# A change to a kernel

A Trainium2 kernel in Tile. Each change is traced through the code before it is run; then its result is given, and at the end why.

## The inputs

From the reference program:

~~~python
kernel_name = 'mk_flamingo_gated_d1_seqx_r8_0289f3'
~~~

The reference program's inputs, by name, type and shape:

~~~text
x: float32 [32, 64, 512]
ctx_4096: float32 [32, 64, 512]
fside_Bx32xSxS2_0: float32 [32, 32, 64, 64]
mask_BxSxS2_bk0: bool [32, 64, 64]
g_xattn: float32 [1]
g_ffn: float32 [1]
L0_xattn_Wq: float32 [512, 4096]
L0_xattn_Wk: float32 [512, 4096]
L0_xattn_Wv: float32 [512, 4096]
L0_xattn_Wo: float32 [4096, 512]
L0_ffn_weight: float32 [512, 512]
L0_ffn_bias: float32 [512]
L0_ffn_lora_A: float32 [3, 16, 512]
L0_ffn_lora_B: float32 [3, 512, 16]
L0_ffn_lora_start_indices: int32 [4]
~~~

## The kernel

This version passes the check below. Lines that stand in the diff are not repeated here, as marked.

~~~python
import math
from contextlib import ExitStack
import concourse.bass as bass
import concourse.tile as tile
from concourse import mybir
from concourse.masks import make_identity
from concourse._compat import with_exitstack
F32 = mybir.dt.float32
F32R = mybir.dt.float32r
I32 = mybir.dt.int32
U8 = mybir.dt.uint8
AF = mybir.ActivationFunctionType
ALU = mybir.AluOpType
AX = mybir.AxisListType
P = 128
D = 512
KT = D // P
H = 32
S = 64
NB = 32
NPH = 2
# ... lines 22 to 66 stand in the diff
        nc.vector.bn_stats(stats, xt)
        nc.vector.bn_aggr(mv, stats)
    def ln_rstd(mv, nm, eng=None):
        eng = eng or nc.vector
        n = mv.shape[1]
        v = st.tile([P, n], F32, tag="v", name=f"v{nm}")
        eng.tensor_scalar(v, mv[:, :, 1], EPS, None, ALU.add)
        y = st.tile([P, n], F32, tag="y", name=f"y{nm}", bufs=3)
        eng.tensor_scalar(y.bitcast(I32), v.bitcast(I32), -0.5, float(0x5F3759DF), ALU.mult, ALU.add)
        eng.tensor_scalar(v, v, -0.5, None, ALU.mult)
        a = st.tile([P, n], F32, tag="a", name=f"a{nm}")
        for it in range(3):
            eng.tensor_tensor(a, y, y, ALU.mult)
# ... lines 80 to 300 stand in the diff
    nc.vector.tensor_scalar(pj4, pi, 4, 3, ALU.logical_shift_right, ALU.bitwise_and)
    target = const.tile([P, 1], F32, name="target")
    nc.vector.tensor_copy(target, pj4)
    nc.vector.tensor_scalar(target, target, 2.0, None, ALU.add)
    lastrow = const.tile([P, 1], F32, name="lastrow")
    nc.vector.tensor_copy(lastrow, pi)
    nc.vector.tensor_scalar(lastrow, lastrow, float(P - 1), None, ALU.is_equal)
    sti = const.tile([P, 4], I32, name="sti")
    nc.sync.dma_start(out=sti, in_=starts.partition_broadcast(P))
    stf = const.tile([P, 4], F32, name="stf")
    nc.vector.tensor_copy(stf, sti)
    bi = const.tile([P, NB], I32, name="bi")
    nc.gpsimd.iota(bi, pattern=[[1, NB]], base=0, channel_multiplier=0)
    bf = const.tile([P, NB], F32, name="bf")
    nc.vector.tensor_copy(bf, bi)
    cnt = const.tile([P, NB], F32, name="cnt")
    nc.vector.tensor_scalar(cnt, bf, stf[:, 0:1], None, ALU.is_ge)
    for j in range(1, 4):
# ... lines 319 to 482 stand in the diff
    import numpy as np
    import concourse.bacc as bacc
    from concourse.bass_utils import run_bass_kernel_spmd
# ... lines 486 to 491 stand in the diff
        "bias": C(A(fside_Bx32xSxS2_0).reshape(NPH, NT, 2, H, S, S).transpose(0, 3, 2, 4, 1, 5)
                  .reshape(NPH, H, P, NT * S)),
# ... lines 494 to 503 stand in the diff
        "lb": C(A(L0_ffn_lora_B).transpose(0, 2, 1).reshape(NL * R, D)),
        "starts": A(L0_ffn_lora_start_indices),
    }
    nc = bacc.Bacc("TRN2", target_bir_lowering=False, num_devices=1)
    args = [nc.dram_tensor(n, a.shape, mybir.dt.from_np(a.dtype), kind="ExternalInput").ap()
            for n, a in arrays.items()]
    args.append(nc.dram_tensor("out", (ntok // P, P, D), F32, kind="ExternalOutput").ap())
    with tile.TileContext(nc) as tc:
        flamingo_block(tc, *args)
    r = run_bass_kernel_spmd(nc, [arrays], core_ids=[0])
    return r.results[0]["out"].reshape(NB, S, D)
~~~

## The check

Each version is built for the chip and then run in the instruction-level simulator with its race detector on. The run must end, and the outputs must be finite and agree with the reference within bounds. A version can fail by a data race, a semaphore race, a deadlock, NaN or inf, wrong values, a read of memory that it has not written, or a refusal by the build. The simulator fills memory that was never written with NaN and refuses most reads of bytes that still belong to an earlier tile. Tile gives a tile its slot at its first write; tiles of one tag take their slots in the order in which the code first writes them, while other ready work may be reordered; a deadlock over slots is found when the kernel is built.

## Change 1, to the kernel above

~~~diff
--- before.py
+++ after.py
@@ -22,45 +22,49 @@
 TP = NB * S // NPH
 NCH = TP // 512
 NT = TP // P
-GV = 4
-GO = 2
+NPR = H // 2
+NG = H // 8
 R = 16
 NL = 3
 EPS = 1e-5
 BIG = 1e30
-NRAW = 8
 SCALE = 1.0 / math.sqrt(128.0)
+X_TAGS = [f"x{i}" for i in range(7)]
+Y_TAGS = [f"y{i}" for i in range(7)] + ["z0", "z1"]
+ORDER = ("p1", "p6", "p5", "p2", "p7", "p3", "p4")
 @with_exitstack
 def flamingo_block(ctx: ExitStack, tc: tile.TileContext, x, ctxT, bias, mask, gx, gf,
                    wq, wk, wv, wo, wffn, bffn, la, lb, starts, out):
     nc = tc.nc
     PS = bass.MemoryType.PSUM
     const = ctx.enter_context(tc.tile_pool(name="const", bufs=1))
-    acts = ctx.enter_context(tc.tile_pool(name="acts", bufs=1))
-    raws = ctx.enter_context(tc.tile_pool(name="raws", bufs=NRAW))
-    wpool = ctx.enter_context(tc.tile_pool(name="w", bufs=2))
-    wvp = ctx.enter_context(tc.tile_pool(name="wv", bufs=1))
-    att = ctx.enter_context(tc.tile_pool(name="att", bufs=1))
-    sm = ctx.enter_context(tc.tile_pool(name="sm", bufs=2))
+    slot = ctx.enter_context(tc.tile_pool(name="slot", bufs=1))
+    wbp = ctx.enter_context(tc.tile_pool(name="wb", bufs=10))
+    rwp = ctx.enter_context(tc.tile_pool(name="rw", bufs=1))
+    kqp = ctx.enter_context(tc.tile_pool(name="kq", bufs=2))
+    rows = ctx.enter_context(tc.tile_pool(name="rows", bufs=4))
     st = ctx.enter_context(tc.tile_pool(name="st", bufs=2))
     dram = ctx.enter_context(tc.tile_pool(name="dram", bufs=1, space=bass.MemoryType.DRAM))
-    pj = ctx.enter_context(tc.tile_pool(name="pj", bufs=4, space=PS))
-    pss = ctx.enter_context(tc.tile_pool(name="pss", bufs=2, space=PS))
-    psv = ctx.enter_context(tc.tile_pool(name="psv", bufs=2, space=PS))
+    psp = ctx.enter_context(tc.tile_pool(name="ps", bufs=8, space=PS))
     ident = const.tile([P, P], F32, name="ident")
     make_identity(nc, ident)
-    pt = const.tile([P, NT, P], F32, name="pt")
-    nc.gpsimd.memset(pt, 0.0)
     x1d = dram.tile([NT * P, D], F32, name="x1d")
-    def split(raw, hi, lo, lo_eng=None):
+    kd = [[dram.tile([P, 2, TP], F32, name=f"kd{p}_{n}") for n in range(NPR)] for p in range(NPH)]
+    vd = [[dram.tile([P, NT, 512], F32, name=f"vd{p}_{g}") for g in range(2 * NG)] for p in range(NPH)]
+    def big(tag, shape, dt, name):
+        return slot.tile(shape, dt, tag=tag, name=name)
+    def psum(name, shape=(P, 512)):
+        return psp.tile(list(shape), F32, tag="ps", name=name)
+    def split(raw, hi, lo, eng):
         nc.scalar.copy(hi, raw)
-        (lo_eng or nc.gpsimd).tensor_tensor(lo, raw, hi.bitcast(F32), ALU.subtract)
+        eng.tensor_tensor(lo, raw, hi.bitcast(F32), ALU.subtract)
     def mm3(ps, terms, start=True, stop=True):
         n = len(terms)
         i = 0
         for (ah, al), (bh, bl) in terms:
             for a, b in ((ah, bh), (ah, bl), (al, bh)):
-                nc.tensor.matmul(ps, a, b, start=start and i == 0, stop=stop and i == 3 * n - 1)
+                nc.tensor.matmul(ps, a, b, start=start and i == 0, stop=stop and i == 3 * n - 1,
+                                 skip_group_check=True)
                 i += 1
     def ln_moments(xt, mv, nm):
         stats = st.tile([P, 6], F32, tag="stats", name=f"stats{nm}")
@@ -80,221 +84,151 @@
             eng.tensor_tensor(a, a, v, ALU.mult)
             eng.tensor_scalar(a, a, 1.5, None, ALU.add)
             eng.tensor_tensor(y, y, a, ALU.mult)
-        return mv, y
-    def ln_stats(tiles, nm):
-        mv = st.tile([P, len(tiles), 2], F32, tag="mv", name=f"mv{nm}", bufs=3)
-        for t, xt in enumerate(tiles):
-            ln_moments(xt, mv[:, t, :], f"{nm}_{t}")
-        return ln_rstd(mv, nm)
-    def ln_apply(xt, stats, t, nm, keep=False):
-        mv, y = stats
-        xn = st.tile([P, D], F32, tag="xn", name=f"xn{nm}") if keep else xt
+        return y
+    def ln_apply(xn, xt, mv, y, t):
         nc.vector.tensor_scalar(xn, xt, mv[:, t, 0:1], y[:, t:t + 1], ALU.subtract, ALU.mult)
-        return xn
-    def transpose_split(xn, hi, lo, t, nm):
-        ps = pj.tile([P, KT, P], F32, tag="pj", name=f"tp{nm}")
+    def transposes(xn, nm):
+        ps = psum(f"tp{nm}", (P, KT, P))
         for kt in range(KT):
             nc.tensor.transpose(ps[:, kt, :], xn[:, kt * P:(kt + 1) * P], ident)
-        h = hi[:, :, t * P:(t + 1) * P]
-        nc.scalar.copy(h, ps)
-        nc.vector.tensor_tensor(lo[:, :, t * P:(t + 1) * P], ps, h.bitcast(F32), ALU.subtract)
-    def act_chunk(kind, c, nm):
-        hi = acts.tile([P, KT, 512], F32R, tag=f"{kind}h{c}", name=f"{kind}h{c}_{nm}")
-        lo = acts.tile([P, KT, 512], F32R, tag=f"{kind}l{c}", name=f"{kind}l{c}_{nm}")
-        return hi, lo
-    def load_row(src, nm):
-        xt = raws.tile([P, D], F32, tag="raw", name=nm)
-        nc.sync.dma_start(out=xt, in_=src)
-        return xt
-    def ctx_chunk(p, c, eng=None):
-        hi, lo = act_chunk("c", c, f"p{p}")
-        for kt in range(KT):
-            split(load_row(ctxT[p * NCH + c, kt], f"craw{p}_{c}_{kt}"), hi[:, kt, :], lo[:, kt, :], eng)
-        return hi, lo
-    def x_stats(p, c, tiles=None):
-        return ln_stats(tiles or [load_row(x[p * NT + c * 4 + t], f"xs{p}_{c}_{t}") for t in range(4)], f"x{p}_{c}")
-    def x_tile(p, stats, xs, t, tiles=None):
-        tt = p * NT + t
-        xt = tiles[t] if tiles else load_row(x[tt], f"xt{tt}")
-        xn = ln_apply(xt, stats[t // 4], t % 4, f"a{tt}")
-        transpose_split(xn, xs[t // 4][0], xs[t // 4][1], t % 4, f"a{tt}")
-    raw_of = {}
-    def fetch(key, src):
-        raw_of[key] = load_row(src, "raw" + "_".join(map(str, key)))
-    def fetch_step(n):
-        for key, src in plan(n):
-            fetch(key, src)
-    def plan(n):
-        h = n % H
-        todo = [(("wk", n), wk[h]), (("wq", n), wq[h])]
-        if n % 2 == 1:
-            todo += [(("wo", n - 1), wo[h - 1]), (("wo", n), wo[h])]
-        g = n // GV + 1
-        if g < NPH * H // GV or n % GV == 0:
-            for kt in {0: range(4) if n == 0 else (), 1: (0,), 2: (1, 2), 3: (3,)}[n % GV]:
-                gg = g if n else 0
-                todo.append((("wv", gg, kt), wv[gg % (H // GV), kt]))
-        return todo
-    wt = {}
-    def prep(key, eng=None):
-        raw = raw_of.pop(key)
-        kind = key[0]
-        nm = "_".join(map(str, key))
-        if kind == "wv":
-            if key[2] == 0:
-                wt[("wv", key[1])] = (wvp.tile([P, KT, 512], F32R, tag="wvh", name=f"{nm}h"),
-                                      wvp.tile([P, KT, 512], F32R, tag="wvl", name=f"{nm}l"))
-            hi, lo = wt[("wv", key[1])]
-            split(raw, hi[:, key[2], :], lo[:, key[2], :], eng)
-            return
-        shape = [P, 512] if kind == "wo" else [P, KT, P]
-        hi = wpool.tile(shape, F32R, tag=kind + "h", name=f"{nm}h")
-        lo = wpool.tile(shape, F32R, tag=kind + "l", name=f"{nm}l")
-        split(raw if kind == "wo" else raw.rearrange("p (k f) -> p k f", k=KT), hi, lo, eng)
-        wt[key] = hi, lo
-    def prep_step(n):
-        for key, src in plan(n):
-            prep(key)
+        return ps
+    def halves(nm):
+        return [rows.tile([P, 512], F32, tag="row", name=f"{nm}{kt}") for kt in range(2)]
+    def act_blocks(f, tags, nm, order=ORDER):
+        b11, b21, b12, b22 = [[f[j][:, 2 * i + kt, :] for kt in range(2)] for j in range(2) for i in range(2)]
+        out = {}
+        cnt = [0]
+        def make(q, raw):
+            t = big(tags[ORDER.index(q)], [P, 2, 2, 512], F32R, f"{nm}{q}")
+            for kt in range(2):
+                cnt[0] += 1
+                split(raw[kt], t[:, 0, kt], t[:, 1, kt], nc.gpsimd if cnt[0] % 3 == 0 else nc.vector)
+            out[q] = [(t[:, 0, kt], t[:, 1, kt]) for kt in range(2)]
+        def sub(o, a, b):
+            for kt in range(2):
+                nc.vector.tensor_tensor(o[kt], a[kt], b[kt], ALU.subtract)
+        t2 = None
+        raw = {"p1": b11, "p2": b21, "p3": b22, "p5": b11, "p7": b12, "p4": b21}
+        for q in order:
+            if q == "p6":
+                sub(b11, b12, b11)
+                sub(b12, b22, b12)
+                raw["p6"] = t2 = halves(f"{nm}t2_")
+                sub(t2, b22, b11)
+            if q == "p4":
+                sub(b21, b21, t2)
+            make(q, raw[q])
+        return out
+    def weight_blocks(raw, tile_of, nm, vec, lo_eng):
+        a11, a12, a21, a22 = raw
+        k = len(a11)
+        n = a11[0].shape[1] * k // 2
+        s2 = halves(f"{nm}s2_") if k == 2 else [rows.tile([P, 2 * n], F32, tag="row", name=f"{nm}s2")]
+        out = {}
+        def make(q, r):
+            t = tile_of(q, f"{nm}{q}")
+            for i in range(k):
+                w = 2 * n // k
+                split(r[i], t[:, 0, i * w:(i + 1) * w], t[:, 1, i * w:(i + 1) * w], lo_eng)
+            out[q] = [(t[:, 0, kt * n:(kt + 1) * n], t[:, 1, kt * n:(kt + 1) * n]) for kt in range(2)]
+        def op(o, a, b, f):
+            for i in range(k):
+                vec.tensor_tensor(o[i], a[i], b[i], f)
+        make("p1", a11)
+        op(a11, a11, a21, ALU.subtract)
+        op(s2, a22, a11, ALU.subtract)
+        make("p6", s2)
+        op(a21, a21, a22, ALU.add)
+        make("p5", a21)
+        make("p2", a12)
+        make("p7", a11)
+        op(a12, a12, s2, ALU.subtract)
+        make("p3", a12)
+        make("p4", a22)
+        return out
+    raw_of, wt = {}, {}
+    def fetch(kind, n, tag):
+        raw = rwp.tile([P, 4 * 256], F32, tag=tag, name=f"raw{kind}{n}")
+        nc.sync.dma_start(out=raw, in_={"k": wk, "q": wq, "o": wo}[kind][n % NPR])
+        raw_of[kind, n] = raw
+    def prep(kind, n):
+        raw = raw_of.pop((kind, n))
+        wt[kind, n] = weight_blocks(
+            [[raw[:, i * 256:(i + 1) * 256]] for i in range(4)],
+            lambda q, nm: wbp.tile([P, 2, 256], F32R, tag="wb", name=nm), f"w{kind}{n}", nc.vector, nc.gpsimd)
+    def fetch_v(p, g, raw):
+        for i in range(4):
+            nc.sync.dma_start(out=raw[i], in_=wv[g, i])
+        raw_of["v", p, g] = raw
+    def prep_v(p, g, rot):
+        wt["v", p, g] = weight_blocks(
+            [[r[:, i * 512:(i + 1) * 512] for i in range(2)] for r in raw_of.pop(("v", p, g))],
+            lambda q, nm: big(rot[(7 * g + ORDER.index(q)) % 9], [P, 2, 1024], F32R, nm),
+            f"wv{p}_{g}", nc.vector, nc.gpsimd)
+    def product(ps, q, w, a, sl, first):
+        if sl is None:
+            terms = [(w[q][kt], a[q][kt]) for kt in range(2)]
+        else:
+            terms = [(tuple(b[:, sl] for b in a[q][kt]), w[q][kt]) for kt in range(2)]
+        mm3(ps, terms, start=first)
+    def unit(w, a, sl, dst, nm, carry=(), last=()):
+        def add(o, i, ps):
+            nc.vector.tensor_tensor(o, ps, i, ALU.add)
+        px = psum(f"px{nm}")
+        product(px, "p1", w, a, sl, True)
+        nc.scalar.copy(dst[1, 0], px)
+        for f in carry:
+            f()
+        py = psum(f"py{nm}")
+        product(py, "p6", w, a, sl, True)
+        add(dst[0, 1], dst[1, 0], py)
+        pz = psum(f"pz{nm}")
+        product(pz, "p5", w, a, sl, True)
+        add(dst[1, 1], dst[1, 0], pz)
+        product(px, "p2", w, a, sl, False)
+        nc.scalar.copy(dst[0, 0], px)
+        product(py, "p7", w, a, sl, False)
+        add(dst[1, 1], dst[1, 1], py)
+        product(pz, "p3", w, a, sl, False)
+        add(dst[0, 1], dst[0, 1], pz)
+        for f in last:
+            f()
+        def end():
+            product(py, "p4", w, a, sl, False)
+            add(dst[1, 0], dst[1, 0], py)
+        return end
+    def k_dst(kt):
+        return {(i, j): kt[:, i, j * 512:(j + 1) * 512] for i in range(2) for j in range(2)}
     def load_mask(p):
         m8 = st.tile([P, 512], U8, tag="m8", name=f"m8{p}", bufs=1)
         nc.sync.dma_start(out=m8, in_=mask[p])
-        mf = raws.tile([P, NT, S], F32, tag="raw", name=f"mf{p}")
+        mf = rows.tile([P, NT, S], F32, tag="row", name=f"mf{p}")
         nc.vector.tensor_copy(mf.rearrange("p a b -> p (a b)"), m8)
         rv = const.tile([P, NT], F32, tag=f"rv{p}", name=f"rv{p}")
         nc.vector.tensor_reduce(rv, mf, AX.X, ALU.max)
+        nc.vector.tensor_scalar(rv, rv, tg["x"], None, ALU.mult)
         madd = const.tile([P, NT, S], F32, tag="madd", name=f"madd{p}")
         nc.vector.tensor_scalar(madd, mf, -1.0, BIG, ALU.add, ALU.mult)
         return madd, rv
-    def proj_T(w, xs, dst, nm, chunks=range(NCH)):
-        for c in chunks:
-            ps = pj.tile([P, 512], F32, tag="pj", name=f"p{nm}_{c}")
-            mm3(ps, [((w[0][:, kt, :], w[1][:, kt, :]), (xs[c][0][:, kt, :], xs[c][1][:, kt, :]))
-                     for kt in range(KT)])
-            nc.scalar.copy(dst[:, c * 512:(c + 1) * 512], ps)
-    def v_tile(w, cs, t, nm):
-        hi, lo = cs[t // 4]
-        sl = slice((t % 4) * P, (t % 4 + 1) * P)
-        ps = pj.tile([P, 512], F32, tag="pj", name=f"pv{nm}_{t}")
-        mm3(ps, [((hi[:, kt, sl], lo[:, kt, sl]), (w[0][:, kt, :], w[1][:, kt, :])) for kt in range(KT)])
-        return ps
-    def v_out(ps, t, nm):
-        vt = att.tile([P, 512], F32, tag=f"v{t}", name=f"v{nm}_{t}")
-        nc.scalar.copy(vt, ps)
-        return vt
-    def v_tiles(w, cs, ts, nm):
-        return [v_out(v_tile(w, cs, t, nm), t, nm) for t in ts]
-    def scores(qT, kT, nm):
-        ps = pss.tile([P, NT, S], F32, tag="pss", name=f"ps{nm}")
-        for t in range(NT):
-            for b in range(2):
-                tok = slice(t * P + b * S, t * P + (b + 1) * S)
-                nc.tensor.matmul(ps[b * S:(b + 1) * S, t, :], qT[:, tok], kT[:, tok], start=True, stop=True)
-        return ps
-    def load_bias(p, h, madd, nm):
-        braw = sm.tile([P, NT, S], F32, tag="braw", name=f"braw{nm}")
-        nc.sync.dma_start(out=braw.rearrange("p a b -> p (a b)"), in_=bias[p, h])
-        nc.gpsimd.tensor_tensor(braw, braw, madd, ALU.add)
-        return braw
-    def softmax(ps, braw, rv, pt, nm):
-        s = sm.tile([P, NT, S], F32, tag="s", name=f"s{nm}", bufs=1)
-        nc.vector.scalar_tensor_tensor(s, ps, SCALE, braw, ALU.mult, ALU.add)
-        mx = st.tile([P, NT], F32, tag="mx", name=f"mx{nm}")
-        nc.vector.tensor_reduce(mx, s, AX.X, ALU.max)
-        nc.vector.tensor_tensor(s, s, mx.unsqueeze(2).to_broadcast([P, NT, S]), ALU.subtract)
-        e = sm.tile([P, NT, S], F32, tag="e", name=f"e{nm}")
-        nc.scalar.activation(e, s, AF.Exp)
-        sums = st.tile([P, NT], F32, tag="sums", name=f"sums{nm}")
-        nc.vector.tensor_reduce(sums, e, AX.X, ALU.add)
-        r = st.tile([P, NT], F32, tag="r", name=f"r{nm}")
-        nc.vector.reciprocal(r, sums)
-        nc.vector.tensor_tensor(r, r, rv, ALU.mult)
-        nc.vector.tensor_tensor(e, e, r.unsqueeze(2).to_broadcast([P, NT, S]), ALU.mult)
-        for b in range(2):
-            for qi in range(2):
-                for ki in range(2):
-                    src = slice(b * 64 + qi * 32, b * 64 + qi * 32 + 32)
-                    dst = slice(b * 64 + ki * 32, b * 64 + ki * 32 + 32)
-                    nc.vector.transpose(pt[dst, :, src.start:src.stop], e[src, :, ki * 32:(ki + 1) * 32])
-    def pv(vs, hg, pt, nm):
-        hi = att.tile([P, TP], F32R, tag=f"ch", name=f"ch{nm}", bufs=2)
-        lo = att.tile([P, TP], F32R, tag=f"cl", name=f"cl{nm}", bufs=2)
-        for c in range(NCH):
-            ps = psv.tile([P, 512], F32, tag="psv", name=f"po{nm}_{c}")
-            for i in range(4):
-                t = c * 4 + i
-                nc.tensor.matmul(ps[:, i * P:(i + 1) * P], vs[t][:, hg * P:(hg + 1) * P], pt[:, t, :],
-                                 start=True, stop=True)
-            sl = slice(c * 512, (c + 1) * 512)
-            nc.scalar.copy(hi[:, sl], ps)
-            nc.vector.tensor_tensor(lo[:, sl], ps, hi[:, sl].bitcast(F32), ALU.subtract)
-        return hi, lo
-    acc = {}
-    def oproj(p, cs, ws, h, t, nm):
-        ps = pj.tile([P, 512], F32, tag="pj", name=f"pa{nm}_{t}")
-        sl = slice(t * P, (t + 1) * P)
-        mm3(ps, [((c[0][:, sl], c[1][:, sl]), w) for c, w in zip(cs, ws)])
-        if h == GO - 1:
-            acc[t] = att.tile([P, 512], F32, tag=f"acc{t}", name=f"acc{p}_{t}")
-            nc.vector.tensor_copy(acc[t], ps)
-        elif h < H - 1:
-            nc.vector.tensor_tensor(acc[t], ps, acc[t], ALU.add)
-        else:
-            nc.vector.scalar_tensor_tensor(acc[t], ps, tg["x"], acc[t], ALU.mult, ALU.add)
     mv2 = const.tile([P, NPH * NT, 2], F32, name="mv2")
-    def residual(p):
-        for t in range(NT):
-            xt = load_row(x[p * NT + t], f"xr{p}_{t}")
-            nc.vector.scalar_tensor_tensor(acc[t], acc[t], tg["x"], xt, ALU.mult, ALU.add)
-    pend = []
-    def o_pair():
-        if len(pend) < GO:
-            return
-        p, h = pend[-1][1:]
-        ws = [wt[("wo", p * H + h - 1)], wt[("wo", p * H + h)]]
-        for t in range(NT):
-            oproj(p, [q[0] for q in pend], ws, h, t, f"{p}_{h}")
-            if h == H - 1:
-                if p < NPH - 1:
-                    nc.sync.dma_start(out=x1d[t * P:(t + 1) * P, :], in_=acc[t])
-                if p == NPH - 1:
-                    ln_moments(acc[t], mv2[:, p * NT + t, :], f"r{p}_{t}")
-                    if t % 4 == 3:
-                        ffn_rstd(p * NCH + t // 4)
-        if h == H - 1 and p < NPH - 1:
-            for t in range(NT):
-                ln_moments(acc[t], mv2[:, p * NT + t, :], f"r{p}_{t}")
-        if h == H - 1 - GO:
-            residual(p)
-        pend.clear()
-    def pv_of(prev):
-        p, h, vs = prev
-        pend.append((pv(vs, h % GV, pt, f"{p}_{h}"), p, h))
-    NS = NPH * H
-    def qk_tiles(n):
-        return (att.tile([P, TP], F32, tag="kT", name=f"kT{n}"), att.tile([P, TP], F32, tag="qT", name=f"qT{n}"))
-    fetch(("wk", 0), wk[0])
-    prep(("wk", 0), nc.vector)
-    cs = [ctx_chunk(0, 0, nc.vector)]
-    for kt in range(KT):
-        fetch(("wv", 0, kt), wv[0, kt])
-    for kt in range(KT):
-        prep(("wv", 0, kt), nc.vector)
-    cs.append(ctx_chunk(0, 1))
-    x0 = []
-    for t in range(NT):
-        xt = att.tile([P, 512], F32, tag=f"acc{t}", name=f"x0_{t}")
-        nc.sync.dma_start(out=xt, in_=x[t])
-        x0.append(xt)
-    fetch(("wq", 0), wq[0])
-    prep(("wq", 0))
-    stats = [x_stats(0, c, x0[c * 4:(c + 1) * 4]) for c in range(NCH)]
     tg = {}
+    fetch("k", 0, "r0")
+    f = [big("f0", [P, KT, 512], F32, "c0_0"), big("f1", [P, KT, 512], F32, "c0_1")]
+    def load_ctx(p, f):
+        for j in range(2):
+            for kt in range(KT):
+                nc.sync.dma_start(out=f[j][:, kt, :], in_=ctxT[p * NCH + j, kt])
+    load_ctx(0, f)
+    fetch("k", 1, "r1")
     for nm, src in (("x", gx), ("f", gf)):
         raw = const.tile([P, 1], F32, name=f"g{nm}r")
         nc.sync.dma_start(out=raw, in_=src.partition_broadcast(P))
         t = const.tile([P, 1], F32, name=f"g{nm}t")
         nc.scalar.activation(t, raw, AF.Tanh)
         tg[nm] = t
+    prep("k", 0)
+    xc = act_blocks(f, X_TAGS, "c0", ("p1", "p2", "p6", "p5", "p7", "p3", "p4"))
+    prep("k", 1)
     pi = const.tile([P, 1], I32, name="pi")
     nc.gpsimd.iota(pi, pattern=[[0, 1]], base=0, channel_multiplier=1)
     pj4 = const.tile([P, 1], I32, name="pj4")
@@ -319,164 +253,311 @@
         nc.vector.scalar_tensor_tensor(cnt, bf, stf[:, j:j + 1], cnt, ALU.is_ge, ALU.add)
     amask = const.tile([P, NB], F32, name="amask")
     nc.vector.tensor_scalar(amask, cnt, target, lastrow, ALU.is_equal, ALU.add)
-    kT, qT = qk_tiles(0)
-    wv_t = wt[("wv", 0)]
-    xs = [act_chunk("x", c, "p0") for c in range(NCH)]
-    proj_T(wt[("wk", 0)], cs, kT, "k0", (0,))
-    vs = v_tiles(wv_t, cs, range(4), "0")
-    proj_T(wt[("wk", 0)], cs, kT, "k0", (1,))
-    madd, rv = load_mask(0)
-    braw = load_bias(0, 0, madd, "0")
-    for t in range(4, NT):
-        x_tile(0, stats, xs, 2 * t - 8, x0)
-        x_tile(0, stats, xs, 2 * t - 7, x0)
-        vs += v_tiles(wv_t, cs, (t,), "0")
-    fetch_step(1)
-    proj_T(wt[("wq", 0)], xs, qT, "q0")
-    prev = None
+    carry = []
+    def x_load(p, t):
+        xt = rows.tile([P, D], F32, tag="row", name=f"xt{p}_{t}")
+        nc.sync.dma_start(out=xt, in_=x[p * NT + t])
+        return xt
+    def x_norm(xt, p, t):
+        mv = st.tile([P, 1, 2], F32, tag="mv", name=f"mv{p}_{t}")
+        ln_moments(xt, mv[:, 0, :], f"x{p}_{t}")
+        ln_apply(xt, xt, mv, ln_rstd(mv, f"x{p}_{t}"), 0)
+    def x_turn(xt, f, p, t):
+        ps = transposes(xt, f"x{p}_{t}")
+        nc.scalar.copy(f[t // 4][:, :, (t % 4) * P:(t % 4 + 1) * P], ps)
+    def stage_a(p, xc, rot):
+        f = [big(f"f{j}", [P, KT, 512], F32, f"xf{p}_{j}") for j in range(2)]
+        xts = {}
+        for n in range(NPR):
+            g = p * NPR + n
+            kt = kqp.tile([P, 2, TP], F32, tag="kq", name=f"kT{g}")
+            carry[:] = [unit(wt.pop(("k", g)), xc, None, k_dst(kt), f"k{g}", tuple(carry))]
+            def store(kt=kt, n=n):
+                for i in range(2):
+                    nc.sync.dma_start(out=kd[p][n][:, i, :], in_=kt[:, i, :])
+            carry.append(store)
+            if n + 1 < NPR and ("k", g + 1) in raw_of:
+                prep("k", g + 1)
+            if n + 2 < NPR:
+                fetch("k", g + 2, f"r{n % 2}")
+            if n == 1:
+                t7 = big(rot[7], [P, 2, 1024], F32, f"wvr{p}_0a")
+                t8 = big(rot[8], [P, 2, 1024], F32, f"wvr{p}_0b")
+                fetch_v(p, 0, [t7[:, 0], t7[:, 1], t8[:, 0], t8[:, 1]])
+            if n == 8:
+                prep_v(p, 0, rot)
+            if 3 <= n < 13 and n % 2 == 1:
+                for t in (n - 5, n - 4):
+                    if t >= 0:
+                        x_turn(xts[t], f, p, t)
+                for t in (n - 3, n - 2):
+                    if t < NT:
+                        xts[t] = x_load(p, t)
+                        x_norm(xts[t], p, t)
+        for g in range(NG):
+            if g + 1 < NG:
+                fetch_v(p, g + 1, [rwp.tile([P, 1024], F32, tag=f"r{i}", name=f"wvr{p}_{g + 1}_{i}") for i in range(4)])
+            for t in range(4):
+                vt = kqp.tile([P, 4, 512], F32, tag="kq", name=f"vt{p}_{g}_{t}")
+                dst = {(i, j): vt[:, i * 2 + j, :] for i in range(2) for j in range(2)}
+                carry[:] = [unit(wt["v", p, g], xc, slice(t * P, (t + 1) * P), dst, f"v{p}_{g}_{t}", tuple(carry))]
+                def store(vt=vt, g=g, t=t):
+                    for i in range(2):
+                        for j in range(2):
+                            nc.sync.dma_start(out=vd[p][2 * g + i][:, j * 4 + t, :], in_=vt[:, i * 2 + j, :])
+                carry.append(store)
+                if t == 1:
+                    if g + 1 < NG:
+                        prep_v(p, g + 1, rot)
+                    else:
+                        xq = act_blocks(f, [rot[(7 * NG + i) % 9] for i in range(7)], f"x{p}")
+            if g == NG - 1:
+                fetch("q", p * NPR, "r0")
+                fetch("q", p * NPR + 1, "r1")
+                prep("q", p * NPR)
+        return xq
+    def stage_b(p, xq, free, tail):
+        madd, rv = load_mask(p)
+        acc_t = [big(free[i], [P, 4, 512], F32, f"acc{p}_{i}") for i in range(2)]
+        acc = [acc_t[t // 4][:, t % 4, :] for t in range(NT)]
+        ch = big(free[2], [P, 2, TP], F32R, f"ch{p}")
+        cl = big(free[3], [P, 2, TP], F32R, f"cl{p}")
+        pt = big(free[4], [P, 2, NT, P], F32, f"pt{p}")
+        sm = big(free[8], [P, 4, NT, S], F32, f"sm{p}")
+        nc.gpsimd.memset(pt, 0.0)
+        def acc_load():
+            for t in range(NT):
+                nc.sync.dma_start(out=acc[t], in_=x[p * NT + t])
+        vq = {}
+        def load_v(q):
+            vq[q] = [big(free[5 + c], [P, 4, 512], F32, f"v{p}_{q}_{c}") for c in range(2)]
+            for c in range(2):
+                nc.sync.dma_start(out=vq[q][c], in_=vd[p][q][:, c * 4:(c + 1) * 4, :])
+        kts = {}
+        def load_k(n):
+            kts[n] = kqp.tile([P, 2, TP], F32, tag="kq", name=f"kB{p}_{n}")
+            nc.sync.dma_start(out=kts[n], in_=kd[p][n])
+        def load_bias(n):
+            for i in range(2):
+                b = sm[:, (2 * n + i) % 4]
+                nc.sync.dma_start(out=b.rearrange("p a b -> p (a b)"), in_=bias[p, 2 * n + i])
+                nc.gpsimd.tensor_tensor(b, b, madd, ALU.add)
+        def scores(n, i, qT, kT):
+            ps = psum(f"ps{p}_{n}_{i}", (P, NT, S))
+            for t in range(NT):
+                for b in range(2):
+                    tok = slice(t * P + b * S, t * P + (b + 1) * S)
+                    nc.tensor.matmul(ps[b * S:(b + 1) * S, t, :], qT[:, i, tok], kT[:, i, tok], start=True, stop=True)
+            return ps
+        def softmax(n, i, ps):
+            nm = f"{p}_{n}_{i}"
+            s = sm[:, (2 * n + i) % 4]
+            nc.vector.scalar_tensor_tensor(s, ps, SCALE, s, ALU.mult, ALU.add)
+            mx = st.tile([P, NT], F32, tag="mx", name=f"mx{nm}")
+            nc.vector.tensor_reduce(mx, s, AX.X, ALU.max)
+            nc.gpsimd.tensor_tensor(s, s, mx.unsqueeze(2).to_broadcast([P, NT, S]), ALU.subtract)
+            nc.scalar.activation(s, s, AF.Exp)
+            r = st.tile([P, NT], F32, tag="r", name=f"r{nm}")
+            nc.vector.tensor_reduce(r, s, AX.X, ALU.add)
+            nc.vector.reciprocal(r, r)
+            nc.vector.tensor_tensor(r, r, rv, ALU.mult)
+            nc.gpsimd.tensor_tensor(s, s, r.unsqueeze(2).to_broadcast([P, NT, S]), ALU.mult)
+            tp = rows.tile([P, NT, S], F32, tag="row", name=f"tp{nm}")
+            nc.vector.transpose(tp.rearrange("p a b -> p (a b)"), s.rearrange("p a b -> p (a b)"))
+            for b in range(2):
+                for qi in range(2):
+                    for ki in range(2):
+                        src = slice(b * 64 + qi * 32, b * 64 + qi * 32 + 32)
+                        dst = slice(b * 64 + ki * 32, b * 64 + ki * 32 + 32)
+                        nc.scalar.copy(pt[dst, i, :, src], tp[src, :, ki * 32:(ki + 1) * 32])
+        def pv(n):
+            for c in range(2):
+                for i in range(2):
+                    ps = psum(f"po{p}_{n}_{i}_{c}")
+                    hg = (2 * n + i) % 4
+                    for t in range(4):
+                        nc.tensor.matmul(ps[:, t * P:(t + 1) * P], vq[n // 2][c][:, t, hg * P:(hg + 1) * P],
+                                         pt[:, i, c * 4 + t, :], start=True, stop=True)
+                    sl = slice(c * 512, (c + 1) * 512)
+                    nc.scalar.copy(ch[:, i, sl], ps)
+                    nc.vector.tensor_tensor(cl[:, i, sl], ps, ch[:, i, sl].bitcast(F32), ALU.subtract)
+        def prep_o(n):
+            raw = raw_of.pop(("o", p * NPR + n))
+            t = big(free[7], [P, 2, 1024], F32R, f"wo{p}_{n}")
+            split(raw, t[:, 0], t[:, 1], nc.gpsimd)
+            wt["o", n] = t
+        def oproj(n, t):
+            w = wt["o", n]
+            ps = psum(f"pa{p}_{n}_{t}")
+            sl = slice(t * P, (t + 1) * P)
+            mm3(ps, [((ch[:, i, sl], cl[:, i, sl]), (w[:, 0, i * 512:(i + 1) * 512], w[:, 1, i * 512:(i + 1) * 512]))
+                     for i in range(2)])
+            nc.vector.tensor_tensor(acc[t], ps, acc[t], ALU.add)
+            if n == NPR - 1 and p < NPH - 1:
+                nc.sync.dma_start(out=x1d[t * P:(t + 1) * P, :], in_=acc[t])
+        late = []
+        for n in range(NPR):
+            g = p * NPR + n
+            qT = kqp.tile([P, 2, TP], F32, tag="kq", name=f"qT{g}")
+            end = unit(wt.pop(("q", g)), xq, None, k_dst(qT), f"q{g}", tuple(carry), tuple(late))
+            carry.clear()
+            late.clear()
+            end()
+            if n == 0:
+                load_k(0)
+                load_bias(0)
+                load_v(0)
+                acc_load()
+                fetch("o", g, "r2")
+            if n:
+                pv(n - 1)
+            pss = [scores(n, i, qT, kts[n]) for i in range(2)]
+            for i in range(2):
+                softmax(n, i, pss[i])
+            if n:
+                for t in range(NT - 1):
+                    oproj(n - 1, t)
+                late.append(lambda n=n: oproj(n - 1, NT - 1))
+            if n + 1 < NPR:
+                load_k(n + 1)
+                load_bias(n + 1)
+                prep("q", g + 1)
+                fetch("o", g + 1, f"r{2 + (n + 1) % 2}")
+                if n % 2 == 0 and n:
+                    load_v(n // 2)
+            if n + 2 < NPR:
+                fetch("q", g + 2, f"r{n % 2}")
+            if n == 0:
+                prep_o(0)
+            else:
+                late.append(lambda n=n: prep_o(n))
+            if n == NPR - 1:
+                for fn in late:
+                    fn()
+                late.clear()
+                tail(acc)
+                pv(n)
+                for t in range(NT):
+                    oproj(n, t)
+                    ln_moments(acc[t], mv2[:, p * NT + t, :], f"r{p}_{t}")
+        return acc
+    act, low, ffn_w, acc1 = {}, {}, {}, []
+    ftags = []
+    rk = [0]
+    def frow(nm):
+        rk[0] += 1
+        return rwp.tile([P, 512], F32, tag=f"r{rk[0] % 4}", name=nm)
     def x1_row(c, t, nm):
         r = (c % NCH) * 4 + t
-        return acc[r] if c // NCH == NPH - 1 else load_row(x1d[r * P:(r + 1) * P, :], f"{nm}{c}_{t}")
-    act, low, ffn_w = {}, {}, {}
+        if c // NCH == NPH - 1:
+            return acc1[r]
+        xt = frow(f"{nm}{c}_{t}")
+        nc.sync.dma_start(out=xt, in_=x1d[r * P:(r + 1) * P, :])
+        return xt
     def ffn_weights():
-        b2h = wpool.tile([P, 512], F32R, tag="wkl", name="b2h")
-        b2l = wpool.tile([P, 512], F32R, tag="wqh", name="b2l")
-        split(raw_of.pop("b2"), b2h, b2l)
-        a2 = wpool.tile([P, KT, P], F32R, tag="wkh", name="a2")
-        nc.gpsimd.memset(a2.bitcast(F32), 0.0)
-        ar = raw_of.pop("a2")
-        nc.scalar.copy(a2[:, :, 0:NL * R], ar)
-        nc.vector.tensor_tensor(a2[:, :, 64:64 + NL * R], ar, a2[:, :, 0:NL * R].bitcast(F32), ALU.subtract)
-        for kt in range(KT):
-            prep(("wv", "f", kt))
-        ffn_w.update(a2=a2, b2=(b2h, b2l), wf=wt[("wv", "f")])
-    def ffn_fetch():
-        ar = st.tile([P, KT, NL * R], F32, tag="xn", name="ar")
+        ar = frow("ar")[:, 0:KT * NL * R].rearrange("p (k r) -> p k r", k=KT)
         nc.sync.dma_start(out=ar, in_=la.rearrange("k p r -> p k r"))
-        br = raws.tile([P, 512], F32, tag="raw", name="br")
+        br = frow("br")
         nc.gpsimd.memset(br, 0.0)
         nc.sync.dma_start(out=br[0:NL * R, :], in_=lb)
         nc.sync.dma_start(out=br[64:64 + NL * R, :], in_=lb)
         nc.sync.dma_start(out=br[P - 1:P, :], in_=bffn.unsqueeze(0))
-        raw_of.update(a2=ar, b2=br)
+        b2 = [wbp.tile([P, 512], F32R, tag="wb", name=f"b2{i}") for i in range(2)]
+        split(br, b2[0], b2[1], nc.gpsimd)
+        a2 = wbp.tile([P, KT, P], F32R, tag="wb", name="a2")
+        nc.gpsimd.memset(a2.bitcast(F32), 0.0)
+        nc.scalar.copy(a2[:, :, 0:NL * R], ar)
+        nc.vector.tensor_tensor(a2[:, :, 64:64 + NL * R], ar, a2[:, :, 0:NL * R].bitcast(F32), ALU.subtract)
+        wf = [big(ftags[i], [P, KT, 512], F32R, f"wf{i}") for i in range(2)]
         for kt in range(KT):
-            fetch(("wv", "f", kt), wffn[kt])
+            raw = frow(f"wfr{kt}")
+            nc.sync.dma_start(out=raw, in_=wffn[kt])
+            split(raw, wf[0][:, kt, :], wf[1][:, kt, :], nc.gpsimd)
+        ffn_w.update(a2=a2, b2=b2, wf=wf)
     def ffn_rstd(c):
-        act[c] = ln_rstd(mv2[:, c * 4:(c + 1) * 4, :], f"f{c}", nc.gpsimd) + act_chunk("cx"[c // NCH], c % NCH, f"f{c}")
-    def ffn_norm(c, t):
-        mv, y = act[c][:2]
-        return ln_apply(x1_row(c, t, "xf"), (mv, y), t, f"f{c}_{t}", c // NCH == NPH - 1)
-    def ffn_tile(c, t, xn=None):
-        hi, lo = act[c][2:]
-        transpose_split(xn or ffn_norm(c, t), hi, lo, t, f"f{c}_{t}")
+        hl = [big(ftags[2 + 2 * (c % 2) + i], [P, KT, 512], F32R, f"fa{c}_{i}") for i in range(2)]
+        act[c] = (ln_rstd(mv2[:, c * 4:(c + 1) * 4, :], f"f{c}"), *hl)
+    def ffn_tile(c, t):
+        y, hi, lo = act[c]
+        xt = x1_row(c, t, "xf")
+        xn = rows.tile([P, D], F32, tag="row", name=f"xn{c}_{t}")
+        ln_apply(xn, xt, mv2[:, c * 4:(c + 1) * 4, :], y, t)
+        ps = transposes(xn, f"f{c}_{t}")
+        h = hi[:, :, t * P:(t + 1) * P]
+        nc.scalar.copy(h, ps)
+        nc.vector.tensor_tensor(lo[:, :, t * P:(t + 1) * P], ps, h.bitcast(F32), ALU.subtract)
     def ffn_lora(c):
-        hi, lo = act[c][2:]
+        y, hi, lo = act[c]
         a2 = ffn_w["a2"]
-        ps = pj.tile([P, 512], F32, tag="pj", name=f"pt{c}")
+        ps = psum(f"pt{c}")
         for kt in range(KT):
             nc.tensor.matmul(ps, a2[:, kt, :], hi[:, kt, :], start=kt == 0, stop=False)
             nc.tensor.matmul(ps, a2[:, kt, :], lo[:, kt, :], start=False, stop=kt == KT - 1)
-        tm = raws.tile([P, 8, S], F32, tag="raw", name=f"tm{c}")
+        tm = frow(f"tm{c}").rearrange("p (a b) -> p a b", b=S)
         nc.vector.scalar_tensor_tensor(
             tm, ps.rearrange("p (a b) -> p a b", b=S), lastrow,
             amask[:, c * 8:(c + 1) * 8].unsqueeze(2).to_broadcast([P, 8, S]), ALU.add, ALU.mult)
-        th = sm.tile([P, 512], F32R, tag="braw", name=f"th{c}")
-        tl = att.tile([P, 512], F32R, tag=("qT", "kT")[c % 2], name=f"tl{c}")
-        split(tm.rearrange("p a b -> p (a b)"), th, tl, nc.vector)
-        low[c] = th, tl
+        tt = kqp.tile([P, 2, 512], F32R, tag="kq", name=f"thl{c}")
+        split(tm.rearrange("p a b -> p (a b)"), tt[:, 0], tt[:, 1], nc.vector)
+        low[c] = tt[:, 0], tt[:, 1]
     def ffn_out(c, t):
-        hi, lo = act[c][2:]
+        y, hi, lo = act[c]
         th, tl = low[c]
         wf = ffn_w["wf"]
         sl = slice(t * P, (t + 1) * P)
-        ps = pj.tile([P, 512], F32, tag="pj", name=f"py{c}_{t}")
+        ps = psum(f"pf{c}_{t}")
         mm3(ps, [((hi[:, kt, sl], lo[:, kt, sl]), (wf[0][:, kt, :], wf[1][:, kt, :])) for kt in range(KT)]
             + [((th[:, sl], tl[:, sl]), ffn_w["b2"])])
         xt = x1_row(c, t, "xo")
-        ot = sm.tile([P, D], F32, tag="e", name=f"ot{c}_{t}")
+        ot = rows.tile([P, D], F32, tag="row", name=f"ot{c}_{t}")
         w = D // 2 if c * 4 + t == NPH * NT - 1 else D
         for d in range(0, D, w):
             nc.vector.scalar_tensor_tensor(ot[:, d:d + w], ps[:, d:d + w], tg["f"], xt[:, d:d + w], ALU.mult, ALU.add)
             nc.sync.dma_start(out=out[c * 4 + t][:, d:d + w], in_=ot[:, d:d + w])
-    for n in range(NS):
-        p, h = divmod(n, H)
-        if n:
-            kT, qT = qk_tiles(n)
-            proj_T(wt[("wk", n)], cs, kT, f"k{n}")
-            if h == 0:
-                madd, rv = load_mask(p)
-            braw = load_bias(p, h, madd, f"{n}")
-            if h == 0:
-                xs = [act_chunk("x", c, f"p{p}") for c in range(NCH)]
-                wv_t = wt[("wv", n // GV)]
-                first = []
-                for t in range(2):
-                    first.append(v_tile(wv_t, cs, t, f"{n}"))
-                    x_tile(p, stats, xs, t)
-                pv_of(prev)
-                vs = [v_out(ps, t, f"{n}") for t, ps in enumerate(first)]
-                for t in range(2, NT):
-                    vs += v_tiles(wv_t, cs, (t,), f"{n}")
-                    x_tile(p, stats, xs, t)
-            if n == NS - 1:
+    rot = Y_TAGS
+    res = X_TAGS
+    for p in range(NPH):
+        xq = stage_a(p, xc, rot)
+        qt = [rot[(7 * NG + i) % 9] for i in range(7)]
+        rest = [t for t in rot if t not in qt]
+        free = res + rest
+        if p < NPH - 1:
+            nf = [big(f"f{j}", [P, KT, 512], F32, f"c{p + 1}_{j}") for j in range(2)]
+            def tail(acc, p=p, nf=nf, qt=qt):
+                load_ctx(p + 1, nf)
+                fetch("k", (p + 1) * NPR, "r0")
+                fetch("k", (p + 1) * NPR + 1, "r1")
+                prep("k", (p + 1) * NPR)
+                tail.xc = act_blocks(nf, qt, f"c{p + 1}")
+            stage_b(p, xq, free, tail)
+            xc = tail.xc
+        else:
+            def tail(acc):
+                acc1.extend(acc)
+                ftags.extend(qt)
+                ffn_weights()
                 ffn_rstd(0)
-                ffn_rstd(1)
-                normed = [ffn_norm(0, t) for t in range(4)]
-            proj_T(wt[("wq", n)], xs, qT, f"q{n}")
-            if h:
-                if n == NS - 1:
-                    ffn_tile(0, 0, normed[0])
-                    ffn_tile(0, 1, normed[1])
-                pv_of(prev)
-                if h % GV == 0:
-                    vs = v_tiles(wt[("wv", n // GV)], cs, range(NT), f"{n}")
-        if n + 1 < NS:
-            prep_step(n + 1)
-        if h == H - 1 and p < NPH - 1:
-            cs = [ctx_chunk(p + 1, c, nc.vector) for c in range(NCH)]
-        if n + 2 < NS:
-            fetch_step(n + 2)
-        if n == NS - 2:
-            ffn_fetch()
-        if n == NS - 1:
-            ffn_weights()
-            ffn_tile(0, 2, normed[2])
-            ffn_tile(0, 3, normed[3])
-            normed = [ffn_norm(1, t) for t in range(4)]
-        ps = scores(qT, kT, f"{n}")
-        softmax(ps, braw, rv, pt, f"{n}")
-        o_pair()
-        if p < NPH - 1 and h in (H - 4, H - 3):
-            if h == H - 4:
-                stats = []
-            stats.append(x_stats(p + 1, h - H + 4))
-        prev = (p, h, vs)
-    ffn_lora(0)
-    for t in range(4):
-        ffn_tile(1, t, normed[t])
-    for t in range(3):
-        ffn_out(0, t)
-    ffn_lora(1)
-    ffn_out(0, 3)
-    pv_of(prev)
-    o_pair()
-    for t in range(3):
-        ffn_out(1, t)
-    ffn_tile(2, 0)
-    ffn_tile(2, 1)
-    ffn_out(1, 3)
-    ffn_tile(2, 2)
-    ffn_tile(2, 3)
-    ffn_lora(2)
-    for t in range(4):
-        ffn_tile(3, t)
-    ffn_out(2, 0)
-    ffn_out(2, 1)
-    ffn_lora(3)
-    ffn_out(2, 2)
-    ffn_out(2, 3)
-    for t in range(4):
-        ffn_out(3, t)
+                for t in range(4):
+                    ffn_tile(0, t)
+                ffn_lora(0)
+                for t in range(4):
+                    ffn_out(0, t)
+            stage_b(p, xq, free, tail)
+            ffn_rstd(1)
+            for t in range(4):
+                ffn_tile(1, t)
+            ffn_lora(1)
+            for t in range(4):
+                ffn_out(1, t)
+            for c in (2, 3):
+                ffn_rstd(c)
+                for t in range(4):
+                    ffn_tile(c, t)
+            for c in (2, 3):
+                ffn_lora(c)
+                for t in range(4):
+                    ffn_out(c, t)
+        res, rot = qt, free
 def kernel(x, ctx_4096, fside_Bx32xSxS2_0, mask_BxSxS2_bk0, g_xattn, g_ffn, L0_xattn_Wq, L0_xattn_Wk,
            L0_xattn_Wv, L0_xattn_Wo, L0_ffn_weight, L0_ffn_bias, L0_ffn_lora_A, L0_ffn_lora_B,
            L0_ffn_lora_start_indices):
@@ -486,6 +567,8 @@
     A = np.asarray
     C = np.ascontiguousarray
     ntok = NB * S
+    def pairs(w):
+        return C(A(w).reshape(2, 2, P, NPR, 2, P).transpose(3, 2, 4, 0, 1, 5).reshape(NPR, P, 1024))
     arrays = {
         "x": C(A(x).reshape(ntok // P, P, D)),
         "ctxT": C(A(ctx_4096).reshape(NPH * NCH, 512, KT, P).transpose(0, 2, 3, 1)),
@@ -494,10 +577,10 @@
         "mask": C(A(mask_BxSxS2_bk0).reshape(NPH, NT, 2, S, S).transpose(0, 2, 3, 1, 4).reshape(NPH, P, NT * S)),
         "gx": A(g_xattn),
         "gf": A(g_ffn),
-        "wq": C(A(L0_xattn_Wq).reshape(KT, P, H, P).transpose(2, 1, 0, 3).reshape(H, P, KT * P)),
-        "wk": C(A(L0_xattn_Wk).reshape(KT, P, H, P).transpose(2, 1, 0, 3).reshape(H, P, KT * P)),
-        "wv": C(A(L0_xattn_Wv).reshape(KT, P, H // GV, GV * P).transpose(2, 0, 1, 3)),
-        "wo": C(A(L0_xattn_Wo).reshape(H, P, D)),
+        "wq": pairs(L0_xattn_Wq),
+        "wk": pairs(L0_xattn_Wk),
+        "wv": C(A(L0_xattn_Wv).reshape(2, 2, P, NG, 2, 512).transpose(3, 4, 0, 2, 1, 5).reshape(NG, 4, P, 1024)),
+        "wo": C(A(L0_xattn_Wo).reshape(NPR, 2, P, D).transpose(0, 2, 1, 3).reshape(NPR, P, 1024)),
         "wffn": C(A(L0_ffn_weight).T.reshape(KT, P, D)),
         "bffn": A(L0_ffn_bias),
         "la": C(A(L0_ffn_lora_A).reshape(NL * R, D).T.reshape(KT, P, NL * R)),
~~~

### Trace

1. Diff in order.
   - Constants: `GV`, `GO` and `NRAW` go; `NPR = 16`, `NG = 4`, `X_TAGS` (7), `Y_TAGS` (9) and `ORDER` come.
   - Pools: `acts`, `raws`, `w`, `wv`, `att`, `sm` and the PSUM pools `pj`, `pss` and `psv` go. `slot`, `wb` (10), `rw`, `kq` (2), `rows` (4) and one 8-slot PSUM pool come, plus DRAM `kd` and `vd`.
   - `mm3` gains `skip_group_check=True`.
   - `act_blocks`, `weight_blocks` and `unit` form 2x2 block products with seven multiplications.
   - `load_mask` folds `tg["x"]` into `rv`.
   - `stage_a` makes K and V and spills them to DRAM. `stage_b` does Q, attention and the output projection.
   - The FFN helpers move to the new pools.
   - The host repacks `wq`, `wk`, `wv` and `wo`.

2. Is the block algebra right? The weight side makes A11, S2 = A22-(A11-A21), S1 = A21+A22, A12, A11-A21, A12-S2 and A22. The activation side makes B11, B21, B22, T1 = B12-B11, T3 = B22-B12, T2 = B22-T1 and B21-T2.
   - `dst[0,0]` = p1+p2. `dst[0,1]` = p1+p6+(p5+p3). `dst[1,1]` = p1+p5+(p6+p7). `dst[1,0]` = p1+(p6+p7+p4).
   - These are Winograd's four sums with p4's sign already folded into `sub(b21, b21, t2)`. In-place order holds: "p2" reads `b21` before "p4" changes it, and "p7" reads `a11` after its subtraction.

3. Host packing. `pairs` gives (n, p, i, dk, kt, col), so the four 256-column pieces are A11, A12, A21 and A22. `wv` gives (g, i, dk, p, kt, 512), the same block order. Both match `k_dst` and the V destination keys.

4. PSUM. `product(px, "p2", ..., False)` adds after `nc.scalar.copy(dst[1, 0], px)` has read the bank. The Trainium skill's PSUM page says an engine read leaves `has_written` alone and permits a synchronised mid-group read. The p1 matmuls set the bits over all 512 columns, so p2 accumulates. Each `psum` tile is 2048 bytes, one bank, and the eight slots are the whole 16 KiB. `py` outlives its unit only until the next unit's carry, so about four slots cover two units.

5. Can V weights starve for slots? Group 0 takes rot 0..6 while its raw data sits in rot 7 and 8. Group 1's p1 and p6 take 7 and 8; p5, p2, p7, p3 and p4 take 0..4.
   - Slots 0..4 held group 0's p1, p6, p5, p2 and p7, released in the order `unit` uses them in its last trip.
   - For group 3 the start is 21 mod 9 = 3, so it holds 3..8 and 0. `xq` takes 1..7, and `rest` is rot[0] and rot[8], its p4 and p3. No cycle is visible.

6. `wb` holds 10, and `prep("k", 0)` plus `prep("k", 1)` write 14 tiles. Tiles 11 to 14 wait for unit k0's products. Those need only `xc`, a `kq` tile and PSUM, and other ready work may pass the waiting copies. That suspicion does not produce a deadlock.

7. `kq`, stage border: the first write of `qT0` precedes the last V unit's carried `end`. The two slots could hold V trips 2 and 3, but trip 2's `end` and `store` ran in trip 3's carry, so one slot drains. In `stage_b` the order is qT0, kB0, kB1, qT1; `scores` frees qT0 and kB0 together.

8. `late`: `oproj(n-1, 7)` runs before `prep_o(n)` overwrites the single `free[7]` slot, and `pv(n)` follows both. Middle trip n=8: `load_v(4)` comes after `pv(7)`, which used `vq[3]`. Last trip n=15: the `late` list is drained, `tail` runs, then `pv(15)`. `prep_o(15)` has its raw from trip 14. Names match.

9. Values and operands: `acc` starts as x and the gate reaches it through `rv`, so the residual is kept. The GpSimd additions in `softmax` use `s`, `mx` and `r`, all SBUF. `pt` is fully zeroed and then its diagonal blocks are filled.

10. SBUF space, in bytes per partition, must be added because the pools are large and all stay open to the end.
    - `slot`: 7 + 9 + f0, f1 = 18 tags, each 2048 fp32 = 8192, giving 147456.
    - `wb`: 10 x 2048 = 20480. `rw`: r0..r3 x 4096 = 16384. `kq`: 2 x 8192 = 16384. `rows`: 4 x 2048 = 8192.
    - Subtotal 208896, exactly 204 KiB.

11. Small pools with 32-byte padding.
    - `const`: ident 512, madd 2048, mv2 128, bi/bf/cnt/amask 512, and twelve little tiles (four gate tiles, pi, pj4, target, lastrow, sti, stf, rv0, rv1) 384. Sum 3584.
    - `st`: m8 512; stats, mv, v, a, mx, r at two slots each and y at three, 15 x 32 = 480. Sum 992.
    - Total 208896 + 3584 + 992 = 213472.

12. The Trainium skill's SBUF page gives 224 KiB active less 16 KiB descriptor scratch, about 208 KiB = 212992. The total exceeds that by 480 bytes. Does padding decide it? Unpadded, the twelve little tiles are 128 and the `st` smalls 304, giving 208896 + 3072 + 640 + 128 + 304 = 213040, still 48 over. The previous kernel's large tiles sum to about 194 KiB plus a few KiB, so it sat clear of this edge and shows nothing about it.

13. Could tags collapse the count? The gate tiles carry separate names in a one-slot pool and both gates stay live, so they are separate. `madd` and `m8` already share one slot each. No pool closes early. The sum stands, with only the word "about" in the limit left open.

14. Weighing: algebra, PSUM accumulation, slot rotation and the `late` order close on their lines. The one finding is the space sum, which is met at the build on every schedule. The forecast is a refusal for lack of SBUF; the remaining doubt is the exact limit, since the excess is under half a KiB.

Verdict before the run: the build refuses it (chance of passing: 39 in 100).

### Result

The version was refused by the build.

~~~text
ValueError: Not enough space for pool "st" with 0.96875 kb per partition, max_allocated=0 in MemoryType.SB. There was 0.34375 kb per partition left
  Pool allocated at kernel.py:46
  line 595, in kernel: flamingo_block(tc, *args)
~~~

## Trying a fix

Steps 10 to 13 found it. The message's 0.96875 kb is step 11's 992 bytes for `st`; 0.34375 kb, or 352 bytes, remain, so 640 are missing, against step 12's 480. One 2048-byte `wb` slot covers that without touching any lifetime.

~~~diff
--- before.py
+++ after.py
@@ -40,5 +40,5 @@
     const = ctx.enter_context(tc.tile_pool(name="const", bufs=1))
     slot = ctx.enter_context(tc.tile_pool(name="slot", bufs=1))
-    wbp = ctx.enter_context(tc.tile_pool(name="wb", bufs=10))
+    wbp = ctx.enter_context(tc.tile_pool(name="wb", bufs=9))
     rwp = ctx.enter_context(tc.tile_pool(name="rw", bufs=1))
     kqp = ctx.enter_context(tc.tile_pool(name="kq", bufs=2))
~~~

Nine `wb` slots return 2048 bytes against 640 missing, leaving 1408 spare. In steady state a carried p4 tile plus seven new weight tiles need eight slots. At the start, five instead of four tiles of `prep("k", 1)` wait for unit k0, whose inputs do not depend on them. The larger risk is a slot deadlock or wrong values that the refusal hid, since nothing after pool allocation has yet been checked. Chance of passing: 64 in 100.

The patched version passed the check.

The run confirms that one 2048-byte slot of `wb` was enough for the build, and that nine slots bring no deadlock or wrong values in the check; the patched version was not run on a chip. The patch cures the fault for the check. It gives up one slot of room for preparing weights ahead, and no part of the block products.

## Why change 1 failed

A pool's whole reservation must fit in what the pools opened before it left in each partition, because none of them closes early; the message shows this rule for the last SBUF pool. The kernel before the change was protected by smaller pools: its large tiles come to about 194 KiB. The printed lines do not explain the 160 bytes between the traced excess and the real one.

On a chip. The build refuses this version, so no program exists and nothing reaches a chip.

The trace in hindsight. The trace reached the real cause: steps 10 to 12 decided it, by adding every pool in bytes. The 208896 of step 10 and the 992 of step 11 recount exactly from the printed tiles.

The size of the excess is false. Step 12 gives 480 bytes where 640 were missing, and step 14's "under half a KiB" fails with it, since 640 is more than 512. Either the pools opened before `st` take more than the 212480 bytes of steps 10 and 11, or the space open to the pools lies below 212992.

The doubt in step 13 over the word "about" is settled by the refusal. The message of the refused version says nothing about the slot questions of steps 5, 6 and 7; the patched version, with one `wb` slot fewer, passed the check, so no deadlock over them shows there.

To carry over. When a change replaces a kernel's pools, add every SBUF pool's tags times slots in padded bytes, the small constant and statistics tiles included. A total only a few hundred bytes under about 208 KiB does not show that the build will accept it, since the space actually left can be smaller than the printed tiles suggest.
